# A change to a kernel

A Trainium2 kernel in Tile for eight cores. Each change is traced through the code before it is run; then its result is given, and at the end why.

## The inputs

From the reference program:

~~~python
kernel_name = 'mk_xattn_seq_d1_seqx_r2_879c67'
_drawn_inputs = setup_float32
def setup_float32(seed: int=0):
    np.random.seed(seed)
    _w = jnp.asarray
    def _rec_inputs():
        import jax
        import jax.numpy as jnp
        _rk = jax.random.key(0)
        x = 7.22e-05 + 1 * jax.random.normal(jax.random.fold_in(_rk, 1), (32, 256, 1024), jnp.float32)
        _lenS = 256 - jax.random.randint(jax.random.fold_in(_rk, 7), (32,), 0, max(1, 256 // 4) + 1, jnp.int32)
        _lenS2 = 256 - jax.random.randint(jax.random.fold_in(_rk, 8), (32,), 0, max(1, 256 // 4) + 1, jnp.int32)
        _ctx_2048P = jax.random.normal(jax.random.fold_in(_rk, 11), (32, 16, 1024), jnp.float32)
        _ctx_2048c = jax.random.dirichlet(jax.random.fold_in(_rk, 511), 0.3 * jnp.ones((16,), jnp.float32), (32, 256))
        _ctx_2048t = jnp.einsum('bsk,bkd->bsd', _ctx_2048c, _ctx_2048P)
        _ctx_2048t = _ctx_2048t * jax.lax.rsqrt(jnp.mean(jnp.square(_ctx_2048t)) + 1e-12) * 0.953939
        ctx_2048 = 4.13588e-05 + 0.999923 * (_ctx_2048t + 0.3 * jax.random.normal(jax.random.fold_in(_rk, 611), (32, 256, 1024), jnp.float32))
        return (x, ctx_2048)
    x, ctx_2048 = _rec_inputs()
    def _L0_xattn_setup():
        import jax, jax.numpy as jnp
        import numpy as np
        B, C, N = (8, 256, 1024)
        key = jax.random.key(0)
        ks = jax.random.split(key, 7)
        s = 1.0 / np.sqrt(C)
        return {'x': jax.random.normal(ks[0], (B, C, N), dtype=jnp.float32), 'y': jax.random.normal(ks[1], (B, C, N), dtype=jnp.float32), 'w_qk': jax.random.normal(ks[2], (C, C), dtype=jnp.float32) * s, 'w_v': jax.random.normal(ks[3], (C, C), dtype=jnp.float32) * s, 'b_v': jax.random.normal(ks[4], (C,), dtype=jnp.float32) * s, 'w_t': jax.random.normal(ks[5], (C, C), dtype=jnp.float32) * s, 'b_t': jax.random.normal(ks[6], (C,), dtype=jnp.float32) * s}
    _L0_xattn_all = _L0_xattn_setup()
    _L0_xattn_in = {k: v for k, v in _L0_xattn_all.items() if k in ('w_qk', 'w_v', 'b_v', 'w_t', 'b_t')}
    del _L0_xattn_all
    return {'x': x, 'ctx_2048': ctx_2048, 'L0_xattn_w_qk': _L0_xattn_in['w_qk'], 'L0_xattn_w_v': _L0_xattn_in['w_v'], 'L0_xattn_b_v': _L0_xattn_in['b_v'], 'L0_xattn_w_t': _L0_xattn_in['w_t'], 'L0_xattn_b_t': _L0_xattn_in['b_t']}
def setup_float32(seed=0):
    import zlib
    import numpy as np
    out = dict(_drawn_inputs(seed))
    spreads = {}
    factors = {}
    for name, (base, spread) in spreads.items():
        noise = np.random.default_rng([zlib.crc32(name.encode()), seed]).standard_normal(out[name].shape)
        drawn = base * np.exp(spread * noise) if base else spread * noise
        out[name] = jnp.asarray(drawn.astype(out[name].dtype))
    for name, factor in factors.items():
        out[name] = (out[name] * factor).astype(out[name].dtype)
    return out
def setup_inputs():
    return {k: jnp.asarray(v).astype(jnp.bfloat16) for k, v in setup_float32(0).items()}
~~~

## The kernel

This version passes the check below.

~~~python
import concourse.bass as bass
from concourse import mybir
from concourse.libnrt import (
    PhysicalAddress,
    get_dma_mask_from_physical,
    logical_to_physical_core_id,
)
from concourse.masks import make_identity
BF = mybir.dt.bfloat16
F32 = mybir.dt.float32
ALU = mybir.AluOpType
ACTF = mybir.ActivationFunctionType
ENG = mybir.EngineType
AX = mybir.AxisListType
NB = 4
DRAM_B = 1
NQ = 4
QW = 256
VP = 264
N_ARMS = 128
N_WARM = 4
def input_shard_spec():
    s = (("core_a", "core_b", "hbm"), None, None)
    return {"x": s, "ctx_2048": s}
def _route(arm, r):
    base = arm.logical - arm.logical % 8
    me = logical_to_physical_core_id(arm.logical, arm.node_id_4, trn_type="TRN2")
    to = logical_to_physical_core_id(base + r, arm.node_id_4, trn_type="TRN2")
    pa = PhysicalAddress.from_phys(to, node_id=arm.node_id_4)
    return pa, get_dma_mask_from_physical(me, to)
def kernel(tc, ins, outs):
    nc = tc.nc
    x, y = ins["x"], ins["ctx_2048"]
    w_qk, w_v, b_v = ins["L0_xattn_w_qk"], ins["L0_xattn_w_v"], ins["L0_xattn_b_v"]
    w_t, b_t = ins["L0_xattn_w_t"], ins["L0_xattn_b_t"]
    out = outs[0]
    with (
        tc.tile_pool(name="const", bufs=1) as cp,
        tc.tile_pool(name="big", bufs=1) as bp,
        tc.tile_pool(name="kxp", bufs=2) as kxp,
        tc.tile_pool(name="ep", bufs=18) as ep,
        tc.tile_pool(name="vp", bufs=2) as vp,
        tc.tile_pool(name="zp", bufs=6) as zp,
        tc.tile_pool(name="st", bufs=8) as st,
        tc.tile_pool(name="pe", bufs=3, space=bass.MemoryType.PSUM) as pe,
        tc.tile_pool(name="pz", bufs=1, space=bass.MemoryType.PSUM) as pz,
        tc.tile_pool(name="pm", bufs=1, space=bass.MemoryType.PSUM) as pm,
        tc.tile_pool(name="dram", bufs=1, space=bass.MemoryType.DRAM) as dp,
    ):
        land = {}
        for b in range(NB):
            for q in range(NQ):
                if b < DRAM_B:
                    land[b, q] = dp.tile([128, 7, 2, QW], BF, name=f"land{b}_{q}")
                else:
                    land[b, q] = bp.tile([128, 7, 2, QW], BF, name=f"land{b}_{q}")
        wqk = cp.tile([128, 2, 256], BF, name="wqk")
        wv = cp.tile([128, 2, 256], BF, name="wv")
        wt = cp.tile([128, 2, 256], BF, name="wt")
        bv = cp.tile([128, 2], BF, name="bv")
        btb = cp.tile([128, 256], BF, name="btb")
        xs = [bp.tile([128, 2, 1024], BF, name=f"xs{b}") for b in range(NB)]
        ys = [bp.tile([128, 2, 1024], BF, name=f"ys{b}") for b in range(NB)]
        xv = [x[b].rearrange("(k p) m -> p k m", p=128) for b in range(NB)]
        yv = [y[b].rearrange("(k p) m -> p k m", p=128) for b in range(NB)]
        nc.sync.dma_start(out=wqk[:], in_=w_qk.rearrange("(k p) c -> p k c", p=128))
        for h in range(2):
            nc.scalar.dma_start(out=xs[0][:, :, h * 512:(h + 1) * 512], in_=xv[0][:, :, h * 512:(h + 1) * 512])
        for h in range(2):
            nc.sync.dma_start(out=ys[0][:, :, h * 512:(h + 1) * 512], in_=yv[0][:, :, h * 512:(h + 1) * 512])
        warm = cp.tile([128, 512], BF, name="warm")
        nc.vector.memset(warm[:], 0.0)
        tiny = cp.tile([128, 1], F32, name="tiny")
        nc.scalar.activation(tiny[:], warm[:, 0:1], ACTF.Exp)
        nc.sync.dma_start(out=wt[:], in_=w_t.rearrange("(k p) c -> p k c", p=128))
        nc.sync.dma_start(out=wv[:], in_=w_v.rearrange("(k p) c -> p k c", p=128))
        with nc.allow_non_contiguous_dma(reason="256 bias elements"):
            nc.sync.dma_start(out=bv[:], in_=b_v.rearrange("(k p) -> p k", p=128))
        nc.sync.dma_start(out=btb[:], in_=b_t.rearrange("(o c) -> o c", o=1).to_broadcast([128, 256]))
        for b in range(1, NB):
            nc.sync.dma_start(out=xs[b][:], in_=xv[b])
            nc.sync.dma_start(out=ys[b][:], in_=yv[b])
        ident = cp.tile([128, 128], BF, name="ident")
        make_identity(nc, ident[:])
        negI = cp.tile([128, 128], BF, name="negI")
        nc.vector.tensor_scalar_mul(negI[:], ident[:], -1.0)
        bvb = cp.tile([128, 2, 128], BF, name="bvb")
        G = cp.tile([128, 2, 256], BF, name="G")
        wtT = cp.tile([128, 2, 256], BF, name="wtT")
        UT = cp.tile([128, 2, 256], BF, name="UT")
        ubn = cp.tile([128, 256], F32, name="ubn")
        cub = cp.tile([128, 256], F32, name="cub")
        with tc.manual_schedule(engines={ENG.PE}):
            wp = pe.tile([128, 1024], F32, name="e")
            for _ in range(N_WARM):
                nc.tensor.matmul(wp[:, 0:512], lhsT=warm[:, 0:128], rhs=warm[:], start=True, stop=True)
            g0 = pm.tile([128, 256], F32, name="mm")
            g1 = pz.tile([128, 256], F32, name="z")
            for ct, g in enumerate((g0, g1)):
                for k in range(2):
                    nc.tensor.matmul(g[:], lhsT=wqk[:, k, ct * 128:(ct + 1) * 128], rhs=wqk[:, k],
                                     start=k == 0, stop=k == 1)
            nc.scalar.copy(G[:, 0], g0[:])
            nc.vector.tensor_copy(G[:, 1], g1[:])
            kx = {}
            def project_k(b, ct, h, p):
                for k in range(2):
                    nc.tensor.matmul(p, lhsT=G[:, k, ct * 128:(ct + 1) * 128],
                                     rhs=xs[b][:, k, h * 512:(h + 1) * 512], start=k == 0, stop=k == 1)
            def project_k_first():
                kx[0] = kxp.tile([128, 2, 1024], BF, name="kx")
                for h in range(2):
                    p = pe.tile([128, 2, 512], F32, name="e")
                    for ct in range(2):
                        project_k(0, ct, h, p[:, ct])
                    nc.scalar.copy(kx[0][:, 0, h * 512:(h + 1) * 512], p[:, 0])
                    nc.vector.tensor_copy(kx[0][:, 1, h * 512:(h + 1) * 512], p[:, 1])
            def project_k_part(b, ct, h):
                if ct == 0 and h == 0:
                    kx[b] = kxp.tile([128, 2, 1024], BF, name="kx")
                p = pm.tile([128, 512], F32, name="mm")
                project_k(b, ct, h, p[:])
                nc.scalar.copy(kx[b][:, ct, h * 512:(h + 1) * 512], p[:])
            def weights_t():
                tp = pz.tile([128, 2, 2, 128], BF, name="z")
                for k in range(2):
                    for c in range(2):
                        nc.tensor.transpose(tp[:, c, k], wt[:, k, c * 128:(c + 1) * 128], ident[:])
                nc.vector.tensor_copy(wtT[:], tp[:].rearrange("p a b c -> p a (b c)"))
                for k in range(2):
                    nc.vector.tensor_copy(bvb[:, k], bv[:, k:k + 1].to_broadcast([128, 128]))
            def weights_u():
                u = pm.tile([128, 2, 256], F32, name="mm")
                for ct in range(2):
                    for k in range(2):
                        nc.tensor.matmul(u[:, ct], lhsT=wv[:, k, ct * 128:(ct + 1) * 128], rhs=wtT[:, k],
                                         start=k == 0, stop=k == 1)
                nc.scalar.copy(UT[:], u[:])
            def weights_b():
                ub = pm.tile([128, 256], F32, name="mm")
                for k in range(2):
                    nc.tensor.matmul(ub[:], lhsT=bvb[:, k], rhs=wtT[:, k], start=k == 0, stop=k == 1)
                nc.vector.tensor_scalar_mul(ubn[:], ub[:], -1e-7)
                nc.vector.tensor_tensor(out=cub[:], in0=ub[:], in1=btb[:], op=ALU.subtract)
            E, rs, vs, zt, res = {}, {}, {}, {}, {}
            def energy(b, i):
                e = pe.tile([128, 1024], F32, name="e")
                for h in range(2):
                    for k in range(2):
                        nc.tensor.matmul(e[:, h * 512:(h + 1) * 512], lhsT=ys[b][:, k, i * 128:(i + 1) * 128],
                                         rhs=kx[b][:, k, h * 512:(h + 1) * 512], start=k == 0, stop=k == 1)
                nm = st.tile([128, 1], F32, name="nm")
                nc.vector.tensor_reduce(nm[:], e[:], axis=AX.X, op=ALU.max, negate=True)
                et = ep.tile([128, 1024], BF, name="E")
                s = st.tile([128, 1], F32, name="s")
                nc.scalar.activation(et[:], e[:], ACTF.Exp, bias=nm[:], accum_out=s[:])
                E[b, i] = et
                r = st.tile([128, 1], F32, name="r")
                nc.vector.reciprocal(r[:], s[:])
                rs[b, i] = r
            def project_v(b, i):
                if i == 0:
                    vs[b] = vp.tile([128, 8, VP], BF, name="vs")
                p = pm.tile([128, 256], F32, name="mm")
                for k in range(2):
                    nc.tensor.matmul(p[:], lhsT=xs[b][:, k, i * 128:(i + 1) * 128], rhs=UT[:, k],
                                     start=k == 0, stop=k == 1)
                nc.scalar.activation(vs[b][:, i, 0:256], p[:], ACTF.Copy, scale=rs[b, i][:])
                nc.vector.tensor_copy(vs[b][:, i, 256:257], rs[b, i][:])
            def attend(b, i):
                if b < NB - 1:
                    z = pz.tile([128, 257], F32, name="z")
                else:
                    z = pe.tile([128, 1024], F32, name="e")
                for n in range(8):
                    nc.tensor.matmul(z[:, 0:257], lhsT=E[b, n][:, i * 128:(i + 1) * 128], rhs=vs[b][:, n, 0:257],
                                     start=n == 0, stop=n == 7)
                rc = st.tile([128, 1], F32, name="rc")
                c = st.tile([128, 1], F32, name="c")
                nc.vector.tensor_scalar_add(c[:], z[:, 256:257], 1e-7)
                nc.vector.reciprocal(rc[:], c[:])
                d = st.tile([128, 256], F32, name="d")
                nc.vector.scalar_tensor_tensor(out=d[:], in0=ubn[:], scalar=rc[:], in1=cub[:],
                                               op0=ALU.mult, op1=ALU.add)
                t = zp.tile([128, 256], BF, name="zt")
                nc.vector.scalar_tensor_tensor(out=t[:], in0=z[:, 0:256], scalar=rc[:], in1=d[:],
                                               op0=ALU.mult, op1=ALU.add)
                zt[b, i] = t
            def final(b, q):
                f = pm.tile([128, 2, QW], F32, name="mm")
                ms = slice(q * QW, (q + 1) * QW)
                for ot in range(2):
                    osl = slice(ot * 128, (ot + 1) * 128)
                    for k in range(2):
                        nc.tensor.matmul(f[:, ot], lhsT=wtT[:, k, osl], rhs=xs[b][:, k, ms],
                                         start=k == 0, stop=False)
                    for j in range(2):
                        nc.tensor.matmul(f[:, ot, j * 128:(j + 1) * 128], lhsT=zt[b, 2 * q + j][:, osl],
                                         rhs=negI[:], start=False, stop=j == 1)
                res[b, q] = bp.tile([128, 2, QW], BF, name=f"res{b}_{q}")
                nc.vector.scalar_tensor_tensor(out=res[b, q][:], in0=f[:], scalar=0.0,
                                               in1=xs[b][:, :, ms], op0=ALU.max, op1=ALU.add)
            project_k_first()
            for s in range(8 * NB + 11):
                b, i = divmod(s, 8)
                if b < NB:
                    energy(b, i)
                if s == 0:
                    weights_t()
                    weights_u()
                    weights_b()
                if 1 <= s <= 8 * NB:
                    project_v(*divmod(s - 1, 8))
                if s >= 9 and s - 9 < 8 * NB:
                    attend(*divmod(s - 9, 8))
                if b + 1 < NB and 4 <= i:
                    project_k_part(b + 1, i % 2, (i - 4) // 2)
                q = s - 9 - 1
                if q >= 0 and q % 2 == 1 and q < 8 * NB:
                    final(q // 8, (q % 8) // 2)
        chunks = [(b, q) for b in range(NB) for q in range(NQ)]
        allands = [land[c][:] for c in chunks]
        dst = out.rearrange("(r b) (k p) m -> b p r k m", b=NB, p=128)
        with tc.collective(replica_groups=[list(range(8))], shared_outs=allands, sems=len(chunks)) as cc:
            for arm in tc.SwitchCoreId([ENG.Pool, ENG.SP], n=N_ARMS):
                me = arm.logical % 8
                if me:
                    pa, mask = _route(arm, 0)
                    for j, (b, q) in enumerate(chunks):
                        cc.remote_dma(land[b, q][:, me - 1], res[b, q][:],
                                      remote_sem=cc.sems[j], pid=pa.pnc,
                                      routing_id=pa.rid, dma_engine_mask=mask)
                else:
                    cc.wait_entry_barrier(synchronizes=allands)
                    inc = 0
                    for r in range(1, 8):
                        base = arm.logical
                        me_p = logical_to_physical_core_id(base + r, arm.node_id_4, trn_type="TRN2")
                        to_p = logical_to_physical_core_id(base, arm.node_id_4, trn_type="TRN2")
                        inc += bin(get_dma_mask_from_physical(me_p, to_p)).count("1")
                    for j, (b, q) in enumerate(chunks):
                        ms = slice(q * QW, (q + 1) * QW)
                        nc.sync.dma_start(out=dst[b, :, 0, :, ms], in_=res[b, q][:])
                        cc.wait_inc(cc.sems[j], inc, acquire=[land[b, q][:]])
                        for k in range(2):
                            nc.sync.dma_start(out=dst[b, :, 1:8, k, ms], in_=land[b, q][:, :, k])
~~~

## The check

Each version is built for the chip and then run in the instruction-level simulator with its race detector on. The run must end, and the outputs must be finite and agree with the reference within bounds. A version can fail by a data race, a semaphore race, a deadlock, NaN or inf, wrong values, a read of memory that it has not written, or a refusal by the build. The simulator fills memory that was never written with NaN and refuses most reads of bytes that still belong to an earlier tile. Tile gives a tile its slot at its first write; tiles of one tag take their slots in the order in which the code first writes them, while other ready work may be reordered; a deadlock over slots is found when the kernel is built.

## Change 1, to the kernel above

~~~diff
--- before.py
+++ after.py
@@ -68,12 +68,8 @@
             nc.scalar.dma_start(out=xs[0][:, :, h * 512:(h + 1) * 512], in_=xv[0][:, :, h * 512:(h + 1) * 512])
         for h in range(2):
             nc.sync.dma_start(out=ys[0][:, :, h * 512:(h + 1) * 512], in_=yv[0][:, :, h * 512:(h + 1) * 512])
-        warm = cp.tile([128, 512], BF, name="warm")
-        nc.vector.memset(warm[:], 0.0)
-        tiny = cp.tile([128, 1], F32, name="tiny")
-        nc.scalar.activation(tiny[:], warm[:, 0:1], ACTF.Exp)
-        nc.sync.dma_start(out=wt[:], in_=w_t.rearrange("(k p) c -> p k c", p=128))
-        nc.sync.dma_start(out=wv[:], in_=w_v.rearrange("(k p) c -> p k c", p=128))
+        for t, w in ((wt, w_t), (wv, w_v)):
+            nc.sync.dma_start(out=t[:], in_=w.rearrange("(k p) c -> p k c", p=128))
         with nc.allow_non_contiguous_dma(reason="256 bias elements"):
             nc.sync.dma_start(out=bv[:], in_=b_v.rearrange("(k p) -> p k", p=128))
         nc.sync.dma_start(out=btb[:], in_=b_t.rearrange("(o c) -> o c", o=1).to_broadcast([128, 256]))
@@ -82,15 +78,89 @@
             nc.sync.dma_start(out=ys[b][:], in_=yv[b])
         ident = cp.tile([128, 128], BF, name="ident")
         make_identity(nc, ident[:])
+        warm = cp.tile([128, 512], BF, name="warm")
+        tiny = cp.tile([128, 1], F32, name="tiny")
         negI = cp.tile([128, 128], BF, name="negI")
-        nc.vector.tensor_scalar_mul(negI[:], ident[:], -1.0)
         bvb = cp.tile([128, 2, 128], BF, name="bvb")
         G = cp.tile([128, 2, 256], BF, name="G")
         wtT = cp.tile([128, 2, 256], BF, name="wtT")
         UT = cp.tile([128, 2, 256], BF, name="UT")
         ubn = cp.tile([128, 256], F32, name="ubn")
         cub = cp.tile([128, 256], F32, name="cub")
-        with tc.manual_schedule(engines={ENG.PE}):
+        kx, E, rs, vs, zt, res = {}, {}, {}, {}, {}, {}
+        late = []
+        def flush():
+            for fn in late:
+                fn()
+            late.clear()
+        def project_k(b, ct, h, p):
+            for k in range(2):
+                nc.tensor.matmul(p, lhsT=G[:, k, ct * 128:(ct + 1) * 128],
+                                 rhs=xs[b][:, k, h * 512:(h + 1) * 512], start=k == 0, stop=k == 1)
+        def energy(b, i):
+            e = pe.tile([128, 1024], F32, name="e")
+            for h in range(2):
+                for k in range(2):
+                    nc.tensor.matmul(e[:, h * 512:(h + 1) * 512], lhsT=ys[b][:, k, i * 128:(i + 1) * 128],
+                                     rhs=kx[b][:, k, h * 512:(h + 1) * 512], start=k == 0, stop=k == 1)
+            return e
+        def softmax(b, i, e):
+            nm = st.tile([128, 1], F32, name="nm")
+            nc.vector.tensor_reduce(nm[:], e[:], axis=AX.X, op=ALU.max, negate=True)
+            et = ep.tile([128, 1024], BF, name="E")
+            s = st.tile([128, 1], F32, name="s")
+            nc.scalar.activation(et[:], e[:], ACTF.Exp, bias=nm[:], accum_out=s[:])
+            E[b, i] = et
+            rs[b, i] = s
+        def row_weight(b, i):
+            if i == 0:
+                vs[b] = vp.tile([128, 8, VP], BF, name="vs")
+            r = st.tile([128, 1], F32, name="r")
+            nc.vector.reciprocal(r[:], rs[b, i][:])
+            nc.vector.tensor_copy(vs[b][:, i, 256:257], r[:])
+            rs[b, i] = r
+        def project_v(b, i, p):
+            for k in range(2):
+                nc.tensor.matmul(p, lhsT=xs[b][:, k, i * 128:(i + 1) * 128], rhs=UT[:, k],
+                                 start=k == 0, stop=k == 1)
+            return lambda: nc.scalar.activation(vs[b][:, i, 0:256], p, ACTF.Copy, scale=rs[b, i][:])
+        def attend(b, i):
+            if b < NB - 1:
+                z = pz.tile([128, 257], F32, name="z")
+            else:
+                z = pe.tile([128, 1024], F32, name="e")
+            for n in range(8):
+                nc.tensor.matmul(z[:, 0:257], lhsT=E[b, n][:, i * 128:(i + 1) * 128], rhs=vs[b][:, n, 0:257],
+                                 start=n == 0, stop=n == 7)
+            c = st.tile([128, 1], F32, name="c")
+            nc.vector.tensor_scalar_add(c[:], z[:, 256:257], 1e-7)
+            rc = st.tile([128, 1], F32, name="rc")
+            nc.vector.reciprocal(rc[:], c[:])
+            d = st.tile([128, 256], F32, name="d")
+            nc.vector.scalar_tensor_tensor(out=d[:], in0=ubn[:], scalar=rc[:], in1=cub[:],
+                                           op0=ALU.mult, op1=ALU.add)
+            t = zp.tile([128, 256], BF, name="zt")
+            nc.vector.scalar_tensor_tensor(out=t[:], in0=z[:, 0:256], scalar=rc[:], in1=d[:],
+                                           op0=ALU.mult, op1=ALU.add)
+            zt[b, i] = t
+        def final(b, q):
+            f = pm.tile([128, 2, QW], F32, name="mm")
+            ms = slice(q * QW, (q + 1) * QW)
+            for ot in range(2):
+                osl = slice(ot * 128, (ot + 1) * 128)
+                for k in range(2):
+                    nc.tensor.matmul(f[:, ot], lhsT=wtT[:, k, osl], rhs=xs[b][:, k, ms],
+                                     start=k == 0, stop=False)
+                for j in range(2):
+                    nc.tensor.matmul(f[:, ot, j * 128:(j + 1) * 128], lhsT=zt[b, 2 * q + j][:, osl],
+                                     rhs=negI[:], start=False, stop=j == 1)
+            res[b, q] = bp.tile([128, 2, QW], BF, name=f"res{b}_{q}")
+            late.append(lambda: nc.vector.scalar_tensor_tensor(
+                out=res[b, q][:], in0=f[:], scalar=0.0, in1=xs[b][:, :, ms], op0=ALU.max, op1=ALU.add))
+        with tc.manual_schedule(engines={ENG.PE, ENG.DVE, ENG.Activation}):
+            nc.vector.memset(warm[:], 0.0)
+            nc.scalar.activation(tiny[:], warm[:, 0:1], ACTF.Exp)
+            nc.vector.tensor_scalar_mul(negI[:], ident[:], -1.0)
             wp = pe.tile([128, 1024], F32, name="e")
             for _ in range(N_WARM):
                 nc.tensor.matmul(wp[:, 0:512], lhsT=warm[:, 0:128], rhs=warm[:], start=True, stop=True)
@@ -102,122 +172,70 @@
                                      start=k == 0, stop=k == 1)
             nc.scalar.copy(G[:, 0], g0[:])
             nc.vector.tensor_copy(G[:, 1], g1[:])
-            kx = {}
-            def project_k(b, ct, h, p):
-                for k in range(2):
-                    nc.tensor.matmul(p, lhsT=G[:, k, ct * 128:(ct + 1) * 128],
-                                     rhs=xs[b][:, k, h * 512:(h + 1) * 512], start=k == 0, stop=k == 1)
-            def project_k_first():
-                kx[0] = kxp.tile([128, 2, 1024], BF, name="kx")
-                for h in range(2):
-                    p = pe.tile([128, 2, 512], F32, name="e")
-                    for ct in range(2):
-                        project_k(0, ct, h, p[:, ct])
-                    nc.scalar.copy(kx[0][:, 0, h * 512:(h + 1) * 512], p[:, 0])
-                    nc.vector.tensor_copy(kx[0][:, 1, h * 512:(h + 1) * 512], p[:, 1])
-            def project_k_part(b, ct, h):
-                if ct == 0 and h == 0:
-                    kx[b] = kxp.tile([128, 2, 1024], BF, name="kx")
-                p = pm.tile([128, 512], F32, name="mm")
-                project_k(b, ct, h, p[:])
-                nc.scalar.copy(kx[b][:, ct, h * 512:(h + 1) * 512], p[:])
-            def weights_t():
-                tp = pz.tile([128, 2, 2, 128], BF, name="z")
-                for k in range(2):
-                    for c in range(2):
-                        nc.tensor.transpose(tp[:, c, k], wt[:, k, c * 128:(c + 1) * 128], ident[:])
-                nc.vector.tensor_copy(wtT[:], tp[:].rearrange("p a b c -> p a (b c)"))
-                for k in range(2):
-                    nc.vector.tensor_copy(bvb[:, k], bv[:, k:k + 1].to_broadcast([128, 128]))
-            def weights_u():
-                u = pm.tile([128, 2, 256], F32, name="mm")
+            kx[0] = kxp.tile([128, 2, 1024], BF, name="kx")
+            for h in range(2):
+                p = pe.tile([128, 2, 512], F32, name="e")
+                hs = slice(h * 512, (h + 1) * 512)
                 for ct in range(2):
-                    for k in range(2):
-                        nc.tensor.matmul(u[:, ct], lhsT=wv[:, k, ct * 128:(ct + 1) * 128], rhs=wtT[:, k],
-                                         start=k == 0, stop=k == 1)
-                nc.scalar.copy(UT[:], u[:])
-            def weights_b():
-                ub = pm.tile([128, 256], F32, name="mm")
-                for k in range(2):
-                    nc.tensor.matmul(ub[:], lhsT=bvb[:, k], rhs=wtT[:, k], start=k == 0, stop=k == 1)
-                nc.vector.tensor_scalar_mul(ubn[:], ub[:], -1e-7)
-                nc.vector.tensor_tensor(out=cub[:], in0=ub[:], in1=btb[:], op=ALU.subtract)
-            E, rs, vs, zt, res = {}, {}, {}, {}, {}
-            def energy(b, i):
-                e = pe.tile([128, 1024], F32, name="e")
-                for h in range(2):
-                    for k in range(2):
-                        nc.tensor.matmul(e[:, h * 512:(h + 1) * 512], lhsT=ys[b][:, k, i * 128:(i + 1) * 128],
-                                         rhs=kx[b][:, k, h * 512:(h + 1) * 512], start=k == 0, stop=k == 1)
-                nm = st.tile([128, 1], F32, name="nm")
-                nc.vector.tensor_reduce(nm[:], e[:], axis=AX.X, op=ALU.max, negate=True)
-                et = ep.tile([128, 1024], BF, name="E")
-                s = st.tile([128, 1], F32, name="s")
-                nc.scalar.activation(et[:], e[:], ACTF.Exp, bias=nm[:], accum_out=s[:])
-                E[b, i] = et
-                r = st.tile([128, 1], F32, name="r")
-                nc.vector.reciprocal(r[:], s[:])
-                rs[b, i] = r
-            def project_v(b, i):
-                if i == 0:
-                    vs[b] = vp.tile([128, 8, VP], BF, name="vs")
-                p = pm.tile([128, 256], F32, name="mm")
-                for k in range(2):
-                    nc.tensor.matmul(p[:], lhsT=xs[b][:, k, i * 128:(i + 1) * 128], rhs=UT[:, k],
-                                     start=k == 0, stop=k == 1)
-                nc.scalar.activation(vs[b][:, i, 0:256], p[:], ACTF.Copy, scale=rs[b, i][:])
-                nc.vector.tensor_copy(vs[b][:, i, 256:257], rs[b, i][:])
-            def attend(b, i):
-                if b < NB - 1:
-                    z = pz.tile([128, 257], F32, name="z")
-                else:
-                    z = pe.tile([128, 1024], F32, name="e")
-                for n in range(8):
-                    nc.tensor.matmul(z[:, 0:257], lhsT=E[b, n][:, i * 128:(i + 1) * 128], rhs=vs[b][:, n, 0:257],
-                                     start=n == 0, stop=n == 7)
-                rc = st.tile([128, 1], F32, name="rc")
-                c = st.tile([128, 1], F32, name="c")
-                nc.vector.tensor_scalar_add(c[:], z[:, 256:257], 1e-7)
-                nc.vector.reciprocal(rc[:], c[:])
-                d = st.tile([128, 256], F32, name="d")
-                nc.vector.scalar_tensor_tensor(out=d[:], in0=ubn[:], scalar=rc[:], in1=cub[:],
-                                               op0=ALU.mult, op1=ALU.add)
-                t = zp.tile([128, 256], BF, name="zt")
-                nc.vector.scalar_tensor_tensor(out=t[:], in0=z[:, 0:256], scalar=rc[:], in1=d[:],
-                                               op0=ALU.mult, op1=ALU.add)
-                zt[b, i] = t
-            def final(b, q):
-                f = pm.tile([128, 2, QW], F32, name="mm")
-                ms = slice(q * QW, (q + 1) * QW)
-                for ot in range(2):
-                    osl = slice(ot * 128, (ot + 1) * 128)
-                    for k in range(2):
-                        nc.tensor.matmul(f[:, ot], lhsT=wtT[:, k, osl], rhs=xs[b][:, k, ms],
-                                         start=k == 0, stop=False)
-                    for j in range(2):
-                        nc.tensor.matmul(f[:, ot, j * 128:(j + 1) * 128], lhsT=zt[b, 2 * q + j][:, osl],
-                                         rhs=negI[:], start=False, stop=j == 1)
-                res[b, q] = bp.tile([128, 2, QW], BF, name=f"res{b}_{q}")
-                nc.vector.scalar_tensor_tensor(out=res[b, q][:], in0=f[:], scalar=0.0,
-                                               in1=xs[b][:, :, ms], op0=ALU.max, op1=ALU.add)
-            project_k_first()
+                    project_k(0, ct, h, p[:, ct])
+                nc.scalar.copy(kx[0][:, 0, hs], p[:, 0])
+                nc.vector.tensor_copy(kx[0][:, 1, hs], p[:, 1])
             for s in range(8 * NB + 11):
                 b, i = divmod(s, 8)
                 if b < NB:
-                    energy(b, i)
+                    e = energy(b, i)
                 if s == 0:
-                    weights_t()
-                    weights_u()
-                    weights_b()
+                    tp = pz.tile([128, 2, 2, 128], BF, name="z")
+                    for k in range(2):
+                        for c in range(2):
+                            nc.tensor.transpose(tp[:, c, k], wt[:, k, c * 128:(c + 1) * 128], ident[:])
+                if s == 1:
+                    u = pm.tile([128, 2, 256], F32, name="mm")
+                    for ct in range(2):
+                        for k in range(2):
+                            nc.tensor.matmul(u[:, ct], lhsT=wv[:, k, ct * 128:(ct + 1) * 128], rhs=wtT[:, k],
+                                             start=k == 0, stop=k == 1)
+                    nc.scalar.copy(UT[:], u[:])
+                    ub = pz.tile([128, 256], F32, name="z")
+                    for k in range(2):
+                        nc.tensor.matmul(ub[:], lhsT=bvb[:, k], rhs=wtT[:, k], start=k == 0, stop=k == 1)
+                lag = 2 if s < 8 else 1
+                flush()
                 if 1 <= s <= 8 * NB:
-                    project_v(*divmod(s - 1, 8))
+                    row_weight(*divmod(s - 1, 8))
+                if lag <= s <= 8 * NB:
+                    vn = [s - lag] if s != 8 else [s - 2, s - 1]
+                    for v, pool in zip(vn, (pm, pz)):
+                        p = pool.tile([128, 256], F32, name="mm" if pool is pm else "z")
+                        project_v(v // 8, v % 8, p[:])()
+                if b < NB:
+                    softmax(b, i, e)
+                if s == 0:
+                    nc.vector.tensor_copy(wtT[:], tp[:].rearrange("p a b c -> p a (b c)"))
+                    for k in range(2):
+                        nc.vector.tensor_copy(bvb[:, k], bv[:, k:k + 1].to_broadcast([128, 128]))
+                if s == 1:
+                    nc.vector.tensor_scalar_mul(ubn[:], ub[:], -1e-7)
+                    nc.vector.tensor_tensor(out=cub[:], in0=ub[:], in1=btb[:], op=ALU.subtract)
                 if s >= 9 and s - 9 < 8 * NB:
                     attend(*divmod(s - 9, 8))
-                if b + 1 < NB and 4 <= i:
-                    project_k_part(b + 1, i % 2, (i - 4) // 2)
+                part = (i - 4 if b == 0 else i / 2) if b + 1 < NB else -1
+                if part in (0, 1, 2, 3):
+                    ct, h = int(part) % 2, int(part) // 2
+                    if part == 0:
+                        kx[b + 1] = kxp.tile([128, 2, 1024], BF, name="kx")
+                    if b == 0:
+                        p = pz.tile([128, 512], F32, name="z")
+                        cp_ = nc.vector.tensor_copy
+                    else:
+                        p = pm.tile([128, 512], F32, name="mm")
+                        cp_ = nc.scalar.copy
+                    project_k(b + 1, ct, h, p[:])
+                    late.append(lambda o=kx[b + 1][:, ct, h * 512:(h + 1) * 512], p=p, cp_=cp_: cp_(o, p[:]))
                 q = s - 9 - 1
                 if q >= 0 and q % 2 == 1 and q < 8 * NB:
                     final(q // 8, (q % 8) // 2)
+            flush()
         chunks = [(b, q) for b in range(NB) for q in range(NQ)]
         allands = [land[c][:] for c in chunks]
         dst = out.rearrange("(r b) (k p) m -> b p r k m", b=NB, p=128)
~~~

### Trace

1. The hunks in order.
 - Head: the `wt` and `wv` loads become a loop. `warm`, `tiny` and `negI` keep their tiles, but their writes move inside the schedule block.
 - `late` and `flush()` are new. Deferred PSUM evacuations wait in that list.
 - `energy` now only issues matmuls into tag `e`. `softmax` does the reduce and Exp (`nm`, `E`, `s`).
 - `row_weight` takes over the reciprocal and column 256 of `vs`.
 - `project_v` takes a PSUM view, and `final` defers its DVE evacuation of `mm`.
 - `manual_schedule` now covers PE, DVE and Activation.
 - The first `kx` projection is inlined. The weight work is split over s=0 and s=1, with `ub` moved to tag `z`.
 - V projections lag by 2 below s=8 and catch up at s=8.
 - K parts for b=0 use `z` and DVE. Later batches use `mm` and ACT at i=0,2,4,6. All their copies are late.

2. Startup. `nc.vector.memset(warm[:], 0.0)` precedes the Exp and the warm matmuls in code. `negI` reads `ident` after `make_identity`, and its first reader is `final`. The loop over (`wt`, `w_t`), (`wv`, `w_v`) issues the same two loads. Each name has its writer ahead of its reader, so this part is sound.

3. PSUM space. `pe` has 3 slots of 4096 bytes, which is 6 banks. `pz` and `pm` have one bank each, so the total is 8. The largest new tile is `p` in `pz`, [128,512] F32 = 2048 bytes, one bank. The sum fits exactly.

4. Can the one-slot tag `z` stop an in-order queue early on?
 - `g1` is copied before s=0.
 - `tp` is written at s=0 and read by the `wtT` copy in the same trip, after softmax(0,0). That softmax needs only `e`.
 - At s=1 `u` reads `wtT`, and `ub` takes `z` after `tp`. `ub` is read by the two DVE lines later in s=1. No PE work after `ub` in that trip blocks the DVE lines before them: row_weight(0,0) needs `s` from s=0, and softmax(0,1) needs `e`, issued ahead.
 The queues advance.

5. V projection and lag.
 - s=1: lag is 2, so there is no V projection. row_weight(0,0) allocates `vs[0]` and replaces `rs[0,0]` with `r`.
 - s=2: row_weight(0,1), then v=0 uses `rs[0,0]`, the reciprocal.
 - s=7: v=5.
 - s=8: lag is 1, and row_weight(0,7) comes first. `vn=[6,7]` then uses `mm` and `z`.
 - s=9: v=8, with `vs[1]` allocated by row_weight(1,0).
 - s=32: v=31.
 All of 0..31 appear once, and attend(0,0) at s=9 has `vs[0]` complete.

6. Do `mm` users collide before their late readers are issued? Parts for b=1,2 fall on even s (8,10,12,14 and 16 to 22). `final` runs when s-10 is odd, so s is odd, from 11 to 41. Each deferred reader is flushed in the next trip before that trip's `pool.tile` projection. The last `final` at s=41 is flushed at s=42. The b=0 parts in `z` at s=4..7 are flushed at s=5..8, and the s=8 `z` projection and the attends follow. No slot cycle appears. The lambdas bind `o`, `p` and `cp_` by default argument. In `final`, `b`, `q`, `f` and `ms` are locals of that call, so late binding does not mix them.

7. SBUF rings.
 - `E` has 18 slots. Tile 18 is first written at s=18, while attend(0,7), the last reader of batch 0, was issued at s=16.
 - `zt` has 6 slots, and `final` consumes pairs: attends 0 and 1 run at s=9 and 10, and `final` runs at s=11 after attend 2.
 - `vs[2]` is first written at s=17, after attend(0,7) at s=16.
 - `st` with 8 slots covers `r`, held at most two trips.
 These hold.

8. Is each `kx` complete before its first energy? The trip order is `e = energy(b, i)`, then later `flush()`, then the part and `late.append(...)`. The closing `flush()` sits outside the `for`.
 - Batch 2: parts at s=8,10,12,14. The last copy is flushed at s=15, and energy(2,0) is at s=16. Complete.
 - Batch 3: the last part is at s=22, flushed at s=23, and energy(3,0) is at s=24. Complete.
 - Batch 1: `part = i - 4` gives parts 0,1,2,3 at s=4,5,6,7. Copies 0,1,2 are issued at s=5,6,7. Part 3 has ct=1, h=1, and its copy into `kx[1][:, 1, 512:1024]` is appended at s=7 after that trip's flush. At s=8 the first call is energy(1,0), and flush comes after it.

9. What does energy(1,0) read? With h=1, k=1 the operand is `rhs=kx[b][:, k, h * 512:(h + 1) * 512]`, which is exactly `kx[1][:, 1, 512:1024]`. Could a dependency order the copy first? Dependencies are drawn from accesses in traced order, so the read is recorded before the write. The result is a write-after-read edge: the DVE copy waits for the matmul. PE order keeps the matmul where it stands as well. The read therefore lands before the write on every schedule.

10. What lies in those bytes? `kxp` has 2 slots: `kx[0]` holds one, and `kx[1]` is the second tile of the tag, so its slot has had no earlier `kx` tile. No other line writes this quarter. The bytes are never-written memory, which the simulator fills with NaN. The NaN would then enter `e[:, 512:1024]`, the Exp and `E[1,0]`. The copy's ordering against the read is kept, so this is not an unordered pair.

11. Weighing. Slot cycles, PSUM space and the V catch-up at s=8 all close. The fault of steps 8 to 10 is certain and comes at s=8, before any output of batch 1. Its direct form is a read of unwritten bytes of `kx[1]`, and NaN in the scores is the same fault seen one step later. The forecast is a failure as a read of memory never written, with NaN as the nearest alternative report.

Verdict before the run: it reads memory that it has not written, or goes out of bounds (chance of passing: 3 in 100).

### Result

The version read memory that it had not written, or went out of bounds.

~~~text
concourse.bass_interp.WorkerFailure: Worker process crashed during simulation: 1 (exit code 1), 2 (exit code 1), 3 (exit code 1), 4 (exit code 1), 5 (exit code 1), 6 (exit code 1), 7 (exit code 1), 8 (exit code 1)
Worker 1 raised RuntimeError: Attempt to read data for sbuf tensor kx_311 (id: 62) accessed memory that's uninitialized
(The other workers' errors are in this exception's `raised`, and on stderr.)
~~~

## Trying a fix

Steps 8 to 10 already found this fault: the refused sbuf tensor `kx_311` (id: 62) is likely `kx[1]`, whose quarter `[:, 1, 512:1024]` energy(1,0) reads at s=8 ahead of `flush()`. All eight workers crash; the quoted error is Worker 1's.

~~~diff
--- before.py
+++ after.py
@@ -184,4 +184,6 @@
                 b, i = divmod(s, 8)
                 if b < NB:
+                    if i == 0:
+                        flush()
                     e = energy(b, i)
                 if s == 0:
~~~

At s=8 the last `kx[1]` copy now precedes energy(1,0), which waits for it. At s=16 and s=24 the early flush only moves the evacuation of a `final`, whose `mm` matmuls are already issued. No tile or byte is added, and slot order stays. The `vs`, `zt`, `E` and `kx` rings recount without a second fault. The remaining risk is a hidden ordering or race report. Chance of passing: 93 in 100.

The patched version passed the check.

The pass confirms that with `flush()` ahead of `e = energy(b, i)` at s=8 the refused read is gone; the patched version was not run on a chip. The patch cures the fault: `energy(1, 0)` now waits for the copy. It gives up only the deferral past that call. At s=16 and s=24 it leaves the DVE and Activation queues in the same order, since `energy` issues only matmuls. Copying part 3 directly within s=7 would be another place to mend.

## Why change 1 failed

The deciding rule is code order: dependencies follow the traced accesses, so a copy issued after a read becomes a write that waits for that read, and cannot supply its data. In the kernel before the change, `project_k_part` issued each copy at once, so the last one fell within s=7.

A chip would be harmed too: by the code's order, the matmul multiplies whatever the slot holds, giving wrong scores for batch 1 (not run).

The trace in hindsight. Steps 8 to 10 decided it, and they hold. The recounts hold as well: finals on odd s from 11 to 41, batch 2 complete at s=15 and batch 3 at s=23. The message settles the choice left in step 11, between a read of unwritten bytes and NaN in the scores: the read itself was refused. The pass of the patched version agrees with the closed checks on slots and the V catch-up at s=8.

To carry over. When evacuations are moved into a deferred list, check for each batch, especially one with its own schedule, that the flush issuing each copy comes before the first read of the bytes which that copy writes in code order, including within the trip where both occur.
